# A change to a kernel

A Trainium2 kernel in raw Bass. Each change is traced through the code before it is run; then its result is given, and at the end why.

## The inputs

The reference program's inputs, by name, type and shape:

~~~text
x: float32 [3327, 128]
adj: float32 [3327, 3327]
L0_gnn_W: float32 [128, 128]
L0_gnn_b: float32 [128]
L1_gnn_Wq: float32 [1024, 128]
L1_gnn_Wk: float32 [1024, 128]
L1_gnn_Wv: float32 [1024, 128]
L1_gnn_Wo: float32 [128, 1024]
L2_gnn_W: float32 [128, 128]
L2_gnn_b: float32 [128]
L3_gnn_weight: float32 [128, 128]
L3_gnn_att_src: float32 [1, 128]
L3_gnn_att_dst: float32 [1, 128]
~~~

## The kernel

This version passes the check below. Parts that the changes do not touch are left out, as marked.

~~~python
from contextlib import ExitStack
import concourse.bass as bass
from concourse import mybir
F32 = mybir.dt.float32
F32R = mybir.dt.float32r
ALU = mybir.AluOpType
ACT = mybir.ActivationFunctionType
AX = mybir.AxisListType
P = 128
N = 3327
F = 128
BLOCKS = -(-N // P)
NP = BLOCKS * P
FULL = (BLOCKS - 1) * P
LAST = N - FULL
HALF = BLOCKS // 2
HEADS = 8
BATCHES = 128
QCOLS = HEADS * F
VG = HEADS + 1
SCALE = float(F) ** -0.5
EPS = 1e-5
BANK = 512
# ... lines 24 to 26 left out
SCORE_ROWS = KROWS + SPLITS
LOWER = P // 2
GROUPS = NP * P
VROWS = NP + 2
# ... lines 31 to 36 stand in the diff
DVE_SLOTS = 2
ADJ_PARTS = ((0, 7), (7, 13), (13, 19), (19, BLOCKS))
FINISH_AT = 9
HIGH, BOUND, ADJ_BOUND = 30.0, 40.0, 5.0
# ... lines 41 to 44 left out
class Chain:
    def __init__(self, eng, sem):
        self.eng, self.sem, self.n = eng, sem, 0
    def __call__(self, ins):
        self.n += 1
        ins.then_inc(self.sem, 1)
        self.eng.wait_ge(self.sem, self.n)
class Memory:
    def __init__(self, nc, stack):
        self.nc, self.stack, self.used = nc, stack, []
        stack.callback(self.clear)
    def clear(self):
        if self.used:
            self.nc.clear_and_free_semaphores(self.used)
            self.nc.all_engine_barrier()
    def sb(self, name, shape, dt=F32):
        return self.stack.enter_context(self.nc.sbuf_tensor(name, list(shape), dt))
    def sem(self, name):
        self.used.append(self.nc.alloc_semaphore(name))
        return self.used[-1]
    def sems(self, name, n):
        return [self.sem(f"{name}{k}") for k in range(n)]
def bcast(ap, n):
    p, a = ap.shape
    return ap.unsqueeze(2).to_broadcast([p, a, n])
def inverse_root(nc, link, root, tmp, value):
    v = nc.vector
    link(v.reciprocal(root, root))
    link(v.tensor_tensor(tmp, root, root, ALU.mult))
    link(v.tensor_tensor(tmp, tmp, value, ALU.mult))
    link(v.tensor_scalar(tmp, tmp, -0.5, 1.5, ALU.mult, ALU.add))
    link(v.tensor_tensor(root, root, tmp, ALU.mult))
def layer_norm(nc, dve, link, x, sq, norm):
    v = nc.vector
    stat, tmp, rstd = norm.stat, norm.tmp, norm.rstd
# ... lines 80 to 84 left out
    v.tensor_scalar(stat[:, :], stat[:, :], 1.0 / F, EPS, ALU.mult, ALU.add).then_inc(norm.var_ready, 1)
    dve.wait_ge(norm.root_ready, 1)
    inverse_root(nc, link, rstd[:, :], tmp[:, :], stat[:, :])
    v.tensor_tensor(x[:, :, :], x[:, :, :], bcast(rstd[:, :], F), ALU.mult).then_inc(norm.done, 1)
def layer_norm_root(nc, act, norm):
    act.wait_ge(norm.var_ready, 1)
    nc.scalar.activation(norm.rstd[:, :], norm.stat[:, :], ACT.Sqrt).then_inc(norm.root_ready, 1)
class Norm:
    def __init__(self, mem, name):
# ... lines 94 to 99 stand in the diff
        tail = mem.sb("o_tail", [VG, P])
        zeroed, ident_made, loaded = mem.sem("zeroed"), mem.sem("ident_made"), mem.sem("setup_loaded")
        block = stack.enter_context(nc.Block())
        @block.gpsimd
        def _(pool):
            nc.gpsimd.memset(keep.ident[:, :], 0.0).then_inc(ident_made, 1)
            pool.wait_ge(ident_made, 1)
            nc.gpsimd.affine_select(out=keep.ident[:, :], in_=keep.ident[:, :], compare_op=ALU.not_equal,
                                    fill=1.0, base=0, pattern=[[-1, P]],
                                    channel_multiplier=1).then_inc(ident_made, 1)
        @block.vector
        def _(dve):
            nc.vector.memset(keep.x[96:P, BLOCKS - 1, :], 0.0).then_inc(zeroed, 1)
            nc.vector.memset(tail[:, :], 1.0).then_inc(zeroed, 1)
            nc.vector.memset(keep.ones[:, :], 1.0)
        @block.sync
        def _(sp):
            sp.dma_start(keep.bias0[:, :], b0.partition_broadcast(P)).then_inc(loaded, LOAD)
            sp.dma_start(keep.bias2[:, :], b2.partition_broadcast(P)).then_inc(loaded, LOAD)
            sp.dma_start(keep.att_src[:, :], att_src[0].partition_broadcast(P)).then_inc(loaded, LOAD)
            sp.dma_start(keep.att_dst[:, :], att_dst.rearrange("a f -> f a")).then_inc(loaded, LOAD)
# ... lines 121 to 126 left out
def adjacency_phase(nc, keep, adj, adj_t):
    regular = adj[0:FULL].rearrange("(i p) m -> i p m", p=P)
    flat_t = adj_t.rearrange("i p j q -> i p (j q)")
    with ExitStack() as stack:
        mem = Memory(nc, stack)
        nat = [mem.sb(f"nat{b}", [P, NP]) for b in range(2)]
        tr = [mem.sb(f"tr{b}", [P, NP]) for b in range(2)]
        positive, floor, tmp = (mem.sb("row_" + x, [P, BLOCKS]) for x in ("positive", "floor", "tmp"))
        degrees, roots = mem.sem("degrees"), mem.sem("roots")
        loaded = mem.sems("adj_loaded", 2)
        padded, summed = mem.sem("adj_padded"), mem.sem("adj_summed")
        turned = mem.sems("half_turned", 2)
        copied = mem.sems("half_copied", 2)
        stored = mem.sems("adj_stored", 2)
        chain = mem.sem("adj_chain")
        block = stack.enter_context(nc.Block())
        @block.sync
        def _(sp):
            def load(i, b):
                sp.dma_start(nat[b][:, 0:N], regular[i]).then_inc(loaded[b], LOAD)
# ... lines 147 to 235 left out
        mem = Memory(nc, stack)
        w = mem.sb(name + "w", [P, F])
        w_t = mem.sb(name + "w_t", [P, F])
        x_t = mem.sb(name + "x_t", [P, BLOCKS, P])
        z = mem.sb(name + "z", [P, BLOCKS, F])
        tile = [mem.sb(f"{name}tile{b}", [P, BLOCKS, P]) for b in range(2)]
        tmp = [mem.sb(f"{name}tmp{b}", [P, F]) for b in range(2)]
        norm = Norm(mem, name)
        w_loaded, turned, copied = mem.sem(name + "w_loaded"), mem.sem(name + "turned"), mem.sem(name + "copied")
        projected, z_ready = mem.sem(name + "projected"), mem.sem(name + "z_ready")
        loaded, acc_ready = mem.sems(name + "loaded", 2), mem.sems(name + "acc_ready", 2)
        added, scaled, done = mem.sems(name + "added", 2), mem.sems(name + "scaled", 2), mem.sems(name + "done", 2)
        chain = mem.sem(name + "chain")
        ps = keep.ps
        w_col = NP
        acc = [ps[:, BANK * b:BANK * b + F] for b in range(2)]
        block = stack.enter_context(nc.Block())
        @block.sync
        def _(sp):
            sp.dma_start(w[:, :], weight).then_inc(w_loaded, LOAD)
            with sp.Fori(0, BLOCKS // 2) as t:
                for b in range(2):
                    sp.wait_ge(acc_ready[b], t)
                    sp.dma_start(tile[b][:, :, :].rearrange("p j q -> p (j q)"),
                                 flat_t[2 * t + b]).then_inc(loaded[b], LOAD)
# ... lines 261 to 323 left out
        def _(act):
            layer_norm_root(nc, act, norm)
def projection_phase(nc, keep, weights, parts_of, norms_of, v_ext):
    with ExitStack() as stack:
        mem = Memory(nc, stack)
        w = mem.sb("wqkv", [P, 3, HEADS, F])
        w_t = mem.sb("wqkv_t", [P, 3, HEADS, P])
        x_t = mem.sb("qkv_x_t", [P, NP])
        parts = [mem.sb(f"qk_parts{b}", [P, SPLITS, HEADS, P]) for b in range(PART_BUFS)]
        norm = [mem.sb(f"qk_norm{b}", [P, P]) for b in range(PART_BUFS)]
        square = [mem.sb(f"qk_square{b}", [P, HEADS, P]) for b in range(2)]
        v_rows = [mem.sb(f"v_rows{b}", [P, BANK, VG]) for b in range(2)]
        w_loaded, x_turned, w_turned = mem.sem("wqkv_loaded"), mem.sem("qkv_x_turned"), mem.sem("wqkv_turned")
        x_copied, w_copied, ones_set = mem.sem("qkv_x_copied"), mem.sem("wqkv_copied"), mem.sem("v_ones_set")
        projected, rounded, squared = mem.sem("qk_projected"), mem.sem("qk_rounded"), mem.sem("qk_squared")
        rested, normed = mem.sem("qk_rested"), mem.sem("qk_normed")
        stored = mem.sems("qk_stored", PART_BUFS)
        v_projected, v_copied, v_stored = mem.sem("v_projected"), mem.sem("v_copied"), mem.sems("v_stored", 2)
        ps = keep.ps
# ... lines 343 to 356 left out
        block = stack.enter_context(nc.Block())
# ... lines 358 to 442 left out
        def _(pool):
            for b in range(2):
                nc.gpsimd.memset(v_rows[b][:, :, HEADS:VG], 1.0).then_inc(ones_set, 1)
# ... lines 446 to 476 left out
        mem = Memory(nc, stack)
        nat = mem.sb("max_nat", [P, NP])
# ... lines 479 to 483 left out
        padded, loaded = mem.sem("max_padded"), mem.sems("max_loaded", 2)
# ... lines 485 to 487 left out
        ps = keep.ps
        pairs = BATCHES // 2
        blocks_of = [(j, min(4, 24 - j)) for j in range(0, 24, 4)] + [(24, 1), (25, 1)]
        block = stack.enter_context(nc.Block())
# ... lines 492 to 525 left out
        def _(pool):
            nc.gpsimd.memset(nat[:, N:NP], 0.0).then_inc(padded, 1)
        @block.scalar
        def _(act):
            act.wait_ge(padded, 1)
            with act.Fori(0, BLOCKS) as i:
                act.wait_ge(nat_loaded, (i + 1) * (3 * LOAD))
                nc.scalar.activation(nat[:, :], nat[:, :], ACT.Copy, scale=2.0 / SCALE).then_inc(nat_scaled, 1)
# ... lines 534 to 566 left out
        mem = Memory(nc, stack)
# ... lines 568 to 572 left out
        mosts, most_known, chain = mem.sem("b_mosts"), mem.sem("b_most_known"), mem.sem("b_chain")
        block = stack.enter_context(nc.Block())
        @block.sync
        def _(sp):
            sp.dma_start(k_len[:, :], k_norms[0:BATCHES * N].rearrange("(d n) -> d n", n=N)).then_inc(k_loaded, LOAD)
            sp.dma_start(q_len[:, :], q_norms[0:BATCHES * N].rearrange("(d n) -> d n", n=N)).then_inc(q_loaded, LOAD)
# ... lines 579 to 598 left out
        def _(act):
            act.wait_ge(squared, 1)
            nc.scalar.activation(q_len[:, :], q_len[:, :], ACT.Sqrt).then_inc(rooted, 1)
        @block.gpsimd
        def _(pool):
            pool.wait_ge(mosts, 2)
            nc.gpsimd.partition_all_reduce(all_most[:, :], most[:, :], P, bass.bass_isa.ReduceOp.max).then_inc(most_known, 1)
def shift_phase(nc, keep, top, q_shift):
    with ExitStack() as stack:
        mem = Memory(nc, stack)
        part = [mem.sb(f"s_part{s}", [P, NP]) for s in range(SPLITS)]
        rounded, rested, stored = mem.sem("s_rounded"), mem.sem("s_rested"), mem.sem("s_stored")
        block = stack.enter_context(nc.Block())
        @block.sync
        def _(sp):
            sp.wait_ge(rounded, 1)
            sp.dma_start(q_shift[0], part[0][:, :]).then_inc(stored, LOAD)
            sp.wait_ge(rested, 1)
            sp.dma_start(q_shift[1], part[1][:, :]).then_inc(stored, LOAD)
            sp.wait_ge(stored, SPLITS * LOAD)
        @block.vector
        def _(dve):
            v = nc.vector
            v.tensor_scalar(part[0][:, :].bitcast(F32R), top[:, :], -1.0, None, ALU.mult).then_inc(rounded, 1)
            dve.wait_ge(rounded, 1)
            v.scalar_tensor_tensor(out=part[1][:, :].bitcast(F32R), in0=top[:, :], scalar=-1.0,
                                   in1=part[0][:, :].bitcast(F32R), op0=ALU.mult, op1=ALU.subtract).then_inc(rested, 1)
def attention_phase(nc, keep, group, pool_blocks, adj_t, k_parts, q_parts, q_shift, v_ext, o_rows):
# ... lines 627 to 637 left out
    pairs = chunks * turns
# ... lines 639 to 665 left out
    half = width // 2
    tiles = [(LOWER, BANK, half), (0, 0, 0)]
    with ExitStack() as stack:
        mem = Memory(nc, stack)
        adj_c = mem.sb(name + "adj", [P, BLOCKS, width])
# ... lines 671 to 677 left out
        loaded, v_loaded, cleared = mem.sems(name + "loaded", 2), mem.sems(name + "v_loaded", 2), mem.sem(name + "cleared")
        scores_ready = mem.sems(name + "scores_ready", 2)
        factored, added, sums_exped, scores_exped, multiplied, batch_summed = (mem.sem(name + x) for x in (
            "factored", "added", "sums_exped", "scores_exped", "multiplied", "batch_summed"))
        acc_read, stored = mem.sem(name + "acc_read"), mem.sem(name + "stored")
        ps = keep.ps
        per_load = len(tiles) * (K_LOADS + Q_LOADS + 1) * LOAD
        per_store = 4 * LOAD
        acc = [ps[:, BANK * (6 + b):BANK * (6 + b) + acc_cols] for b in range(2)]
# ... lines 687 to 701 left out
        block = stack.enter_context(nc.Block())
        @block.sync
        def _(sp):
            def load(d, b, at):
                for row, _, begin in tiles:
                    cols = bass.ds(at + begin, half)
                    load_k(sp, k_tile[b], row, k_of[d], loaded[b])
                    load_q(sp, q_tile[b], row, half, q_of[d, :, cols], loaded[b])
                    sp.dma_start(q_tile[b][row + KROWS:row + SCORE_ROWS, :], shift_of[d, :, cols]
                                 ).then_inc(loaded[b], LOAD)
# ... lines 712 to 853 left out
        def _(pool):
            for b in range(2):
                nc.gpsimd.memset(k_tile[b][:, :], 1.0).then_inc(cleared, 1)
            if n_pool:
                with pool.Fori(0, chunks) as c:
                    with pool.Fori(0, turns) as t:
                        for k in range(units):
                            b, j = divmod(k, BLOCKS)
                            if by_pool[j]:
# ... lines 863 to 865 left out
                                nc.gpsimd.tensor_tensor(flat(k), flat(k), adj_c[:, j, :],
                                                        ALU.mult).then_inc(multiplied, 1)
        @block.vector
        def _(dve):
            v = nc.vector
            def finish(b, batch):
                dve.wait_ge(batch_summed, batch)
                v.tensor_copy(o_tile[b][:, :], acc[b]).then_inc(acc_read, 1)
            v.memset(ps[:, BANK * 6:], 1.0).then_inc(cleared, 1)
            dve.wait_ge(cleared, 3)
            with dve.Fori(0, chunks) as c:
                with dve.Fori(0, turns) as t:
                    for k in range(units):
# ... lines 879 to 882 left out
                        if not by_pool[j]:
                            dve.wait_ge(scores_ready[False], batch * n_dve + (dve_rank[j] + 1))
                            v.scalar_tensor_tensor(
                                out=halves(flat(k)), in0=score(j), scalar=SCALE / 2, in1=halves(adj_c[:, j, :]),
                                op0=ALU.mult, op1=ALU.add
                            ).then_inc(added, 1)
                        if j == FINISH_AT:
# ... lines 890 to 1054 stand in the diff
                pe.wait_ge(tau_ready, i + 1)
                for lo, to in ((0, 7 * BANK - NP), (7 * BANK - NP, DEN_COLS)):
                    for g in range(4):
                        ins = nc.tensor.matmul(ps[32 * g:32 * (g + 1), NP + lo:NP + to], ones[0:rows, :],
                                               tau[i % 2][0:rows, DEN_COLS * g + lo:DEN_COLS * g + to],
                                               start=begin, stop=end, skip_group_check=True)
                ins.then_inc(summed, 1)
                pe.wait_ge(both_ready, i + 1)
                for at in range(0, NP, BANK):
                    to = min(at + BANK, NP)
# ... lines 1065 to 1075 stand in the diff
            for k in range(rest // P):
# ... lines 1077 to 1104 stand in the diff
                nc.gpsimd.memset(nat[b][:, N:NP], 1.0).then_inc(padded, 1)
            nc.gpsimd.memset(den_of[:, :], 0.0).then_inc(padded, 1)
            nc.gpsimd.memset(ones[:, :], 1.0).then_inc(padded, 1)
        @block.vector
# ... lines 1109 to 1130 stand in the diff
                b, rows = i % 2, rows_of[i]
# ... lines 1132 to 1141 stand in the diff
                v.tensor_tensor(both[b][0:rows, :], tau[b][0:rows, :], nat_i[0:rows, :], ALU.mult).then_inc(both_ready, 1)
                if i >= 1:
# ... lines 1144 to 1162 stand in the diff
        self.x = mem.sb("x", [P, BLOCKS, F])
        self.ident = mem.sb("ident", [P, P])
        self.ones = mem.sb("ones", [P, 1])
        self.bias0, self.bias2 = mem.sb("bias0", [P, F]), mem.sb("bias2", [P, F])
        self.att_src, self.att_dst = mem.sb("att_src", [P, F]), mem.sb("att_dst", [P, 1])
        self.rowsum, self.absmax = mem.sb("rowsum", [P, BLOCKS]), mem.sb("absmax", [P, BLOCKS])
        self.deg0, self.deg2 = mem.sb("deg0", [P, BLOCKS]), mem.sb("deg2", [P, BLOCKS])
def program(nc, x, adj, w0, b0, wq, wk, wv, wo, w2, b2, w3, att_src, att_dst, out):
    def scratch(name, shape, dt=F32):
        return nc.dram_tensor(name, shape, dt).ap()
    adj_t = scratch("adj_t", (BLOCKS, P, BLOCKS, P))
# ... lines 1174 to 1176 left out
    v_ext, o_rows = scratch("v_ext", (2 * P, VROWS, VG)), scratch("o_rows", (VG, GROUPS))
    with ExitStack() as stack:
        keep = Kept(Memory(nc, stack))
# ... lines 1180 to 1191 left out
            shift_phase(nc, keep, top, q_shift)
        with nc.If(bounded < 1):
            for group in reversed(CHUNK_GROUPS):
                attention_phase(nc, keep, group, (), adj_t, k_parts, q_parts, q_shift, v_ext, o_rows)
# ... lines 1196 to 1204 stand in the diff
    import numpy as np
    import concourse.bacc as bacc
    from concourse.bass_utils import run_bass_kernel_spmd
    nc = bacc.Bacc("TRN2", target_bir_lowering=False, num_devices=1)
# ... lines 1209 to 1217 left out
~~~

## The check

Each version is built for the chip and then run in the instruction-level simulator with its race detector on. The run must end, and the outputs must be finite and agree with the reference within bounds. A version can fail by a data race, a semaphore race, a deadlock, NaN or inf, wrong values, a read of memory that it has not written, or a refusal by the build. The simulator fills memory that was never written with NaN and refuses most reads of bytes that still belong to an earlier tile.

## Change 1, to the kernel above

~~~diff
--- before.py
+++ after.py
@@ -31,6 +31,9 @@
 LOAD = 16
 PART_BUFS = 4
 EDGE_LOADS = 3
+TILE_BUFS = 3
+ACC_BUFS = 3
+O_BUFS = 6
 DEN_COLS = 6 * P
 LEAK = 0.2
 CHUNK_GROUPS = ((0, 2, 7), (14, 2, 6))
@@ -94,6 +97,37 @@
         self.stat, self.tmp, self.rstd = (mem.sb(f"{name}_{x}", [P, BLOCKS]) for x in ("stat", "tmp", "rstd"))
         self.var_ready, self.root_ready, self.done = (mem.sem(f"{name}_{x}") for x in (
             "var_ready", "root_ready", "norm_done"))
+class RowNorm:
+    def __init__(self, mem, name, group):
+        self.group = group
+        self.stats, self.moments = mem.sb(name + "_stats", [P, BLOCKS, 6]), mem.sb(name + "_moments", [P, BLOCKS, 2])
+        self.var, self.rstd, self.tmp = (mem.sb(f"{name}_{x}", [P, BLOCKS]) for x in ("var", "rstd", "tmp"))
+        self.var_ready, self.root_ready, self.normed = (mem.sem(f"{name}_{x}") for x in (
+            "var_ready", "root_ready", "normed"))
+    def blocks(self, t):
+        return range(self.group * t, self.group * (t + 1))
+    def columns(self, tile, t):
+        return tile[:, self.group * t:self.group * (t + 1)]
+    def moments_of(self, nc, link, x, t):
+        v, last = nc.vector, self.blocks(t)[-1]
+        for i in self.blocks(t):
+            ins = v.bn_stats(self.stats[:, i, :], x[:, i, :])
+        link(ins)
+        for i in self.blocks(t):
+            ins = v.bn_aggr(self.moments[:, i, :], self.stats[:, i, :])
+        link(ins)
+        var = self.moments[:, self.blocks(t)[0]:last + 1, 1:2].rearrange("p i a -> p (i a)")
+        v.tensor_scalar(self.columns(self.var, t), var, EPS, None, ALU.add).then_inc(self.var_ready, 1)
+    def root(self, nc, act, t):
+        act.wait_ge(self.var_ready, t + 1)
+        nc.scalar.activation(self.columns(self.rstd, t), self.columns(self.var, t), ACT.Sqrt).then_inc(self.root_ready, 1)
+    def scale(self, nc, dve, link, x, t):
+        dve.wait_ge(self.root_ready, t + 1)
+        inverse_root(nc, link, self.columns(self.rstd, t), self.columns(self.tmp, t), self.columns(self.var, t))
+        for i in self.blocks(t):
+            ins = nc.vector.tensor_scalar(x[:, i, :], x[:, i, :], self.moments[:, i, 0:1], self.rstd[:, i:i + 1],
+                                          ALU.subtract, ALU.mult)
+        ins.then_inc(self.normed, 1)
 def setup_phase(nc, keep, x_in, b0, b2, att_src, att_dst, o_rows):
     with ExitStack() as stack:
         mem = Memory(nc, stack)
@@ -890,165 +924,334 @@
                             finish(1 - b, batch)
             dve.wait_ge(stored, (chunks * BATCHES - 2) * per_store)
             finish(1, chunks * BATCHES)
-def output_phase(nc, keep, wo, o_rows):
+class Second:
+    def __init__(self, mem):
+        self.w = mem.sb("g2w", [P, F])
+        self.z = mem.sb("g2z", [P, BLOCKS, F])
+        self.tile = [mem.sb(f"g2tile{b}", [P, BLOCKS, P]) for b in range(TILE_BUFS)]
+        self.w_loaded, self.loaded = mem.sem("g2w_loaded"), mem.sems("g2loaded", TILE_BUFS)
+    def load(self, sp, adj_t, i):
+        b = i % TILE_BUFS
+        sp.dma_start(self.tile[b][:, :, :].rearrange("p j q -> p (j q)"), adj_t[i].rearrange("p j q -> p (j q)")
+                     ).then_inc(self.loaded[b], LOAD)
+class Edge:
+    def __init__(self, mem):
+        self.w, self.w_t = mem.sb("e_w", [P, F]), mem.sb("e_w_t", [P, F])
+        self.att, self.by_dst = mem.sb("e_att", [P, P]), mem.sb("e_by_dst", [P, P])
+        self.h = mem.sb("e_h", [P, BLOCKS, F])
+        self.dst = mem.sb("e_dst", [P, NP])
+        self.src = mem.sb("e_src", [P, BLOCKS])
+        self.nat = [mem.sb(f"e_nat{b}", [P, NP]) for b in range(EDGE_LOADS)]
+        self.w_loaded, self.loaded = mem.sem("e_w_loaded"), mem.sems("e_loaded", EDGE_LOADS)
+    def load(self, sp, adj, i):
+        b = i % EDGE_LOADS
+        if i < BLOCKS - 1:
+            sp.dma_start(self.nat[b][:, 0:N], adj[P * i:P * (i + 1)]).then_inc(self.loaded[b], LOAD)
+        else:
+            sp.dma_start(self.nat[b][0:112, 0:N], adj[FULL:FULL + 112]).then_inc(self.loaded[b], LOAD)
+            sp.dma_start(self.nat[b][112:LAST, 0:N], adj[FULL + 112:N]).then_inc(self.loaded[b], LOAD)
+def output_phase(nc, keep, wo, o_rows, adj_t, w2, second):
     x = keep.x
     rows = o_rows.rearrange("h (i r c) -> i r h c", r=P, c=P)
+    pairs = BLOCKS // 2
     with ExitStack() as stack:
         mem = Memory(nc, stack)
         w = mem.sb("wo", [P, P, HEADS])
         w_t = mem.sb("wo_t", [P, HEADS, F])
-        o = [mem.sb(f"o_rows{b}", [P, VG, P]) for b in range(2)]
+        o = [mem.sb(f"o_rows{b}", [P, VG, P]) for b in range(O_BUFS)]
         inv = [mem.sb(f"o_inv{b}", [P, P]) for b in range(2)]
         o_t = [mem.sb(f"o_t{b}", [P, HEADS, P]) for b in range(2)]
-        sq = mem.sb("wo_sq", [P, BLOCKS, F])
-        norm = Norm(mem, "wo")
+        x_t = [mem.sb(f"o_x_t{b}", [P, 2 * P]) for b in range(2)]
+        norm = RowNorm(mem, "wo", 2)
         w_loaded, w_turned, w_copied = mem.sem("wo_loaded"), mem.sem("wo_turned"), mem.sem("wo_copied")
-        loaded, inverted, scaled = mem.sems("o_loaded", 2), mem.sems("o_inverted", 2), mem.sems("o_scaled", 2)
-        turned, copied = mem.sems("o_turned", 2), mem.sems("o_copied", 2)
-        projected, added = mem.sems("o_projected", 2), mem.sems("o_added", 2)
+        loaded = mem.sems("o_loaded", O_BUFS)
+        inverted, scaled, turned, copied, projected, added = (mem.sem("o_" + n) for n in (
+            "inverted", "scaled", "turned", "copied", "projected", "added"))
+        x_turned, x_copied, xw_done, z_ready = (mem.sem("o_" + n) for n in ("x_turned", "x_copied", "xw_done", "z_ready"))
         chain = mem.sem("wo_chain")
         ps = keep.ps
+        x_bank, xw_bank = ps[:, 6 * BANK:6 * BANK + 2 * P], ps[:, 7 * BANK:7 * BANK + 2 * F]
         block = stack.enter_context(nc.Block())
         @block.sync
         def _(sp):
             sp.dma_start(w[:, :, :].rearrange("p c h -> p (c h)"), wo).then_inc(w_loaded, LOAD)
-            with sp.Fori(0, BLOCKS // 2) as t:
-                for b in range(2):
-                    sp.wait_ge(turned[b], t)
-                    sp.dma_start(o[b][:, :, :], rows[2 * t + b]).then_inc(loaded[b], LOAD)
+            for i in range(BLOCKS):
+                if i >= O_BUFS:
+                    sp.wait_ge(turned, i - O_BUFS + 1)
+                sp.dma_start(o[i % O_BUFS][:, :, :], rows[i]).then_inc(loaded[i % O_BUFS], LOAD)
+                if i == O_BUFS - 1:
+                    sp.dma_start(second.w[:, :], w2).then_inc(second.w_loaded, LOAD)
+                    for b in range(TILE_BUFS):
+                        second.load(sp, adj_t, b)
         @block.tensor
         def _(pe):
+            def turn_x(t):
+                pe.wait_ge(norm.normed, t + 1)
+                if t:
+                    pe.wait_ge(x_copied, t)
+                for b in range(2):
+                    ins = nc.tensor.transpose(x_bank[:, P * b:P * (b + 1)], x[:, 2 * t + b, :], keep.ident[:, :])
+                ins.then_inc(x_turned, 1)
+            def project(t):
+                pe.wait_ge(x_copied, t + 1)
+                if t:
+                    pe.wait_ge(z_ready, t)
+                for b in range(2):
+                    ins = nc.tensor.matmul(xw_bank[:, F * b:F * (b + 1)], x_t[t % 2][:, P * b:P * (b + 1)],
+                                           second.w[:, :], start=True, stop=True)
+                ins.then_inc(xw_done, 1)
             pe.wait_ge(w_loaded, LOAD)
             for h in range(HEADS):
                 ins = nc.tensor.transpose(ps[:, P * h:P * (h + 1)], w[:, :, h], keep.ident[:, :])
             ins.then_inc(w_turned, 1)
             pe.wait_ge(w_copied, 1)
-            with pe.Fori(0, BLOCKS // 2) as t:
-                for b in range(2):
-                    pe.wait_ge(scaled[b], t + 1)
-                    pe.wait_ge(copied[b], t)
+            pe.wait_ge(second.w_loaded, LOAD)
+            for t in range(pairs):
+                for i in (2 * t, 2 * t + 1):
+                    pe.wait_ge(scaled, i + 1)
+                    if i >= 2:
+                        pe.wait_ge(copied, i - 1)
                     for h in range(HEADS):
-                        at = QCOLS * b + P * h
-                        ins = nc.tensor.transpose(ps[:, at:at + P], o[b][:, h, :], keep.ident[:, :])
-                    ins.then_inc(turned[b], 1)
-                for b in range(2):
-                    pe.wait_ge(copied[b], t + 1)
-                    pe.wait_ge(added[b], t)
-                    at = BANK * (4 + b)
+                        at = QCOLS * (i % 2) + P * h
+                        ins = nc.tensor.transpose(ps[:, at:at + P], o[i % O_BUFS][:, h, :], keep.ident[:, :])
+                    ins.then_inc(turned, 1)
+                for i in (2 * t, 2 * t + 1):
+                    pe.wait_ge(copied, i + 1)
+                    if i >= 2:
+                        pe.wait_ge(added, i - 1)
+                    at = BANK * (4 + i % 2)
                     for h in range(HEADS):
-                        ins = nc.tensor.matmul(ps[:, at:at + F], o_t[b][:, h, :], w_t[:, h, :],
+                        ins = nc.tensor.matmul(ps[:, at:at + F], o_t[i % 2][:, h, :], w_t[:, h, :],
                                                start=h == 0, stop=h == HEADS - 1)
-                    ins.then_inc(projected[b], 1)
+                    ins.then_inc(projected, 1)
+                if t >= 1:
+                    turn_x(t - 1)
+                if t >= 2:
+                    project(t - 2)
+            turn_x(pairs - 1)
+            project(pairs - 2)
+            project(pairs - 1)
         @block.scalar
         def _(act):
-            act.wait_ge(w_copied, 1)
-            with act.Fori(0, BLOCKS // 2) as t:
-                for b in range(2):
-                    act.wait_ge(turned[b], t + 1)
-                    act.wait_ge(projected[b], t)
-                    nc.scalar.activation(o_t[b][:, :, :].rearrange("p h r -> p (h r)"),
-                                         ps[:, QCOLS * b:QCOLS * (b + 1)], ACT.Copy).then_inc(copied[b], 1)
-            layer_norm_root(nc, act, norm)
+            def copy_x(t):
+                act.wait_ge(x_turned, t + 1)
+                if t >= 2:
+                    act.wait_ge(xw_done, t - 1)
+                nc.scalar.activation(x_t[t % 2][:, :], x_bank, ACT.Copy).then_inc(x_copied, 1)
+            for t in range(pairs):
+                for i in (2 * t, 2 * t + 1):
+                    act.wait_ge(turned, i + 1)
+                    if i >= 2:
+                        act.wait_ge(projected, i - 1)
+                    nc.scalar.activation(o_t[i % 2][:, :, :].rearrange("p h r -> p (h r)"),
+                                         ps[:, QCOLS * (i % 2):QCOLS * (i % 2 + 1)], ACT.Copy).then_inc(copied, 1)
+                if t >= 1:
+                    copy_x(t - 1)
+                norm.root(nc, act, t)
+            copy_x(pairs - 1)
         @block.vector
         def _(dve):
             v = nc.vector
+            link = Chain(dve, chain)
+            def divide(i):
+                row = o[i % O_BUFS]
+                dve.wait_ge(loaded[i % O_BUFS], (i // O_BUFS + 1) * LOAD)
+                v.reciprocal(inv[i % 2][:, :], row[:, HEADS, :]).then_inc(inverted, 1)
+                dve.wait_ge(inverted, i + 1)
+                v.tensor_tensor(row[:, 0:HEADS, :], row[:, 0:HEADS, :],
+                                inv[i % 2][:, :].unsqueeze(1).to_broadcast([P, HEADS, P]), ALU.mult).then_inc(scaled, 1)
+            def scale_z(t):
+                dve.wait_ge(xw_done, t + 1)
+                v.tensor_tensor(second.z[:, 2 * t:2 * t + 2, :], xw_bank.rearrange("p (i f) -> p i f", f=F),
+                                bcast(keep.deg2[:, 2 * t:2 * t + 2], F), ALU.mult).then_inc(z_ready, 1)
             dve.wait_ge(w_turned, 1)
             v.tensor_copy(w_t[:, :, :].rearrange("p h f -> p (h f)"), ps[:, 0:QCOLS]).then_inc(w_copied, 1)
-            with dve.Fori(0, BLOCKS // 2) as t:
-                for b in range(2):
-                    dve.wait_ge(loaded[b], (t + 1) * LOAD)
-                    v.reciprocal(inv[b][:, :], o[b][:, HEADS, :]).then_inc(inverted[b], 1)
-                    dve.wait_ge(inverted[b], t + 1)
-                    v.tensor_tensor(o[b][:, 0:HEADS, :], o[b][:, 0:HEADS, :],
-                                    inv[b][:, :].unsqueeze(1).to_broadcast([P, HEADS, P]),
-                                    ALU.mult).then_inc(scaled[b], 1)
-                for b in range(2):
-                    x_i = x[:, bass.ds(2 * t + b, 1), :].rearrange("p a f -> p (a f)")
-                    dve.wait_ge(projected[b], t + 1)
-                    v.tensor_tensor(x_i, ps[:, BANK * (4 + b):BANK * (4 + b) + F], x_i, ALU.add).then_inc(added[b], 1)
-            for b in range(2):
-                dve.wait_ge(added[b], BLOCKS // 2)
-            layer_norm(nc, dve, Chain(dve, chain), x, sq, norm)
-def edge_phase(nc, keep, adj, weight, out):
-    regular = adj[0:FULL].rearrange("(i p) m -> i p m", p=P)
-    x = keep.x
+            divide(0)
+            divide(1)
+            for t in range(pairs):
+                if t + 1 < pairs:
+                    divide(2 * t + 2)
+                    divide(2 * t + 3)
+                for i in (2 * t, 2 * t + 1):
+                    dve.wait_ge(projected, i + 1)
+                    at = BANK * (4 + i % 2)
+                    v.tensor_tensor(x[:, i, :], ps[:, at:at + F], x[:, i, :], ALU.add).then_inc(added, 1)
+                dve.wait_ge(added, 2 * t + 2)
+                norm.moments_of(nc, link, x, t)
+                norm.scale(nc, dve, link, x, t)
+                if t >= 2:
+                    scale_z(t - 2)
+            scale_z(pairs - 2)
+            scale_z(pairs - 1)
+def second_phase(nc, keep, adj_t, adj, w3, second, edge):
+    x, deg, bias = keep.x, keep.deg2, keep.bias2
+    pairs = BLOCKS // 2
     with ExitStack() as stack:
         mem = Memory(nc, stack)
-        w, w_t = mem.sb("e_w", [P, F]), mem.sb("e_w_t", [P, F])
-        x_t = mem.sb("e_x_t", [P, NP])
-        h = mem.sb("e_h", [P, BLOCKS, F])
-        dst = mem.sb("e_dst", [P, NP])
-        att, by_dst = mem.sb("e_att", [P, P]), mem.sb("e_by_dst", [P, P])
-        src, low_src = mem.sb("e_src", [P, BLOCKS]), mem.sb("e_low_src", [P, BLOCKS])
+        tmp = [mem.sb(f"g2tmp{b}", [P, F]) for b in range(2)]
+        x_t = [mem.sb(f"g2x_t{b}", [P, 2 * P]) for b in range(2)]
+        by_src = [mem.sb(f"g2by_src{b}", [P, 2, F]) for b in range(2)]
+        norm = RowNorm(mem, "g2", 2)
+        acc_ready, added, scaled, done = (mem.sem("g2" + n) for n in ("acc_ready", "added", "scaled", "done"))
+        att_set, w_turned, w_copied, by_dst_done, by_dst_copied = (mem.sem("g2" + n) for n in (
+            "att_set", "w_turned", "w_copied", "by_dst_done", "by_dst_copied"))
+        x_turned, x_copied, h_done, h_copied, by_src_set, src_summed = (mem.sem("g2" + n) for n in (
+            "x_turned", "x_copied", "h_done", "h_copied", "by_src_set", "src_summed"))
+        chain = mem.sem("g2chain")
+        ps = keep.ps
+        acc = [ps[:, BANK * b:BANK * b + F] for b in range(ACC_BUFS)]
+        x_bank, h_bank, dst_bank = (ps[:, BANK * b:BANK * b + 2 * P] for b in (ACC_BUFS, ACC_BUFS + 1, ACC_BUFS + 2))
+        w_bank = ps[:, BANK * 7:BANK * 7 + P]
+        block = stack.enter_context(nc.Block())
+        @block.sync
+        def _(sp):
+            sp.dma_start(edge.w[:, :], w3).then_inc(edge.w_loaded, LOAD)
+            for i in range(TILE_BUFS, BLOCKS):
+                sp.wait_ge(acc_ready, i - TILE_BUFS + 1)
+                second.load(sp, adj_t, i)
+            for b in range(EDGE_LOADS):
+                edge.load(sp, adj, b)
+        @block.tensor
+        def _(pe):
+            def turn_x(t):
+                pe.wait_ge(norm.normed, t + 1)
+                if t:
+                    pe.wait_ge(x_copied, t)
+                for b in range(2):
+                    ins = nc.tensor.transpose(x_bank[:, P * b:P * (b + 1)], x[:, 2 * t + b, :], keep.ident[:, :])
+                ins.then_inc(x_turned, 1)
+            def project(t):
+                pe.wait_ge(x_copied, t + 1)
+                if t:
+                    pe.wait_ge(h_copied, 2 * t)
+                for b in range(2):
+                    nc.tensor.matmul(h_bank[:, F * b:F * (b + 1)], x_t[t % 2][:, P * b:P * (b + 1)], edge.w_t[:, :],
+                                     start=True, stop=True)
+                nc.tensor.matmul(dst_bank, edge.by_dst[:, :], x_t[t % 2][:, :], start=True, stop=True).then_inc(h_done, 1)
+            for i in range(BLOCKS):
+                b, t = i % TILE_BUFS, i // 2
+                pe.wait_ge(second.loaded[b], (i // TILE_BUFS + 1) * LOAD)
+                if i >= ACC_BUFS:
+                    pe.wait_ge(added, i - ACC_BUFS + 1)
+                for j in range(BLOCKS):
+                    ins = nc.tensor.matmul(acc[i % ACC_BUFS], second.tile[b][:, j, :], second.z[:, j, :],
+                                           start=j == 0, stop=j == BLOCKS - 1)
+                ins.then_inc(acc_ready, 1)
+                if i == 0:
+                    pe.wait_ge(edge.w_loaded, LOAD)
+                    nc.tensor.transpose(w_bank, edge.w[:, :], keep.ident[:, :]).then_inc(w_turned, 1)
+                elif i == 1:
+                    pe.wait_ge(att_set, 1)
+                    pe.wait_ge(w_copied, 1)
+                    nc.tensor.matmul(w_bank, edge.w[:, :], edge.att[:, :], start=True, stop=True).then_inc(by_dst_done, 1)
+                elif i == 3:
+                    pe.wait_ge(by_dst_copied, 1)
+                if i % 2 and t >= 1:
+                    turn_x(t - 1)
+                if i % 2 and t >= 2:
+                    project(t - 2)
+            project(pairs - 2)
+            turn_x(pairs - 1)
+            project(pairs - 1)
+        @block.scalar
+        def _(act):
+            def copy_x(t):
+                act.wait_ge(x_turned, t + 1)
+                if t >= 2:
+                    act.wait_ge(h_done, t - 1)
+                nc.scalar.activation(x_t[t % 2][:, :], x_bank, ACT.Copy).then_inc(x_copied, 1)
+            def copy_h(t):
+                act.wait_ge(h_done, t + 1)
+                nc.scalar.activation(edge.h[:, 2 * t:2 * t + 2, :].rearrange("p i f -> p (i f)"), h_bank, ACT.Copy
+                                     ).then_inc(h_copied, 1)
+                nc.scalar.activation(edge.dst[:, 2 * P * t:2 * P * (t + 1)], dst_bank, ACT.Copy).then_inc(h_copied, 1)
+            for t in range(pairs):
+                if t >= 1:
+                    copy_x(t - 1)
+                if t >= 2:
+                    copy_h(t - 2)
+                norm.root(nc, act, t)
+            copy_h(pairs - 2)
+            copy_x(pairs - 1)
+            copy_h(pairs - 1)
+        @block.vector
+        def _(dve):
+            v = nc.vector
+            link = Chain(dve, chain)
+            def sum_src(t):
+                dve.wait_ge(h_copied, 2 * t + 2)
+                v.tensor_tensor(by_src[t % 2][:, :, :], edge.h[:, 2 * t:2 * t + 2, :],
+                                keep.att_src[:, :].unsqueeze(1).to_broadcast([P, 2, F]), ALU.mult).then_inc(by_src_set, 1)
+                dve.wait_ge(by_src_set, t + 1)
+                v.reduce_sum(edge.src[:, 2 * t:2 * t + 2], by_src[t % 2][:, :, :], AX.X).then_inc(src_summed, 1)
+            v.tensor_copy(edge.att[:, :], keep.att_dst[:, :].to_broadcast([P, P])).then_inc(att_set, 1)
+            for i in range(BLOCKS):
+                b, t = i % 2, i // 2
+                dve.wait_ge(acc_ready, i + 1)
+                v.tensor_tensor(tmp[b][:, :], acc[i % ACC_BUFS], second.z[:, i, :], ALU.add).then_inc(added, 1)
+                dve.wait_ge(added, i + 1)
+                v.scalar_tensor_tensor(out=tmp[b][:, :], in0=tmp[b][:, :], scalar=deg[:, i:i + 1], in1=bias[:, :],
+                                       op0=ALU.mult, op1=ALU.add).then_inc(scaled, 1)
+                dve.wait_ge(scaled, i + 1)
+                v.scalar_tensor_tensor(out=x[:, i, :], in0=tmp[b][:, :], scalar=0.0, in1=x[:, i, :],
+                                       op0=ALU.max, op1=ALU.add).then_inc(done, 1)
+                if i == 0:
+                    dve.wait_ge(w_turned, 1)
+                    v.tensor_copy(edge.w_t[:, :], w_bank).then_inc(w_copied, 1)
+                if b == 0:
+                    continue
+                dve.wait_ge(done, i + 1)
+                norm.moments_of(nc, link, x, t)
+                norm.scale(nc, dve, link, x, t)
+                if t == 0:
+                    dve.wait_ge(by_dst_done, 1)
+                    v.tensor_copy(edge.by_dst[:, :], w_bank).then_inc(by_dst_copied, 1)
+                if t >= 3:
+                    sum_src(t - 3)
+            for t in range(pairs - 3, pairs):
+                sum_src(t)
+def edge_phase(nc, keep, adj, out, edge):
+    x, h, dst, src, nat = keep.x, edge.h, edge.dst, edge.src, edge.nat
+    with ExitStack() as stack:
+        mem = Memory(nc, stack)
+        low_src = mem.sb("e_low_src", [P, BLOCKS])
         ones = mem.sb("e_ones", [P, 32])
-        nat = [mem.sb(f"e_nat{b}", [P, NP]) for b in range(EDGE_LOADS)]
-        edge = [mem.sb(f"e_edge{b}", [P, NP]) for b in range(2)]
+        edges = [mem.sb(f"e_edge{b}", [P, NP]) for b in range(2)]
         tau = [mem.sb(f"e_tau{b}", [P, NP]) for b in range(2)]
         both = [mem.sb(f"e_both{b}", [P, NP]) for b in range(2)]
-        sq = both[0][:, :].rearrange("p (i f) -> p i f", f=F)
-        z_t = edge[0]
+        z_t = edges[0]
         rest = NP - 4 * DEN_COLS
         den_of = mem.sb("e_den_of", [P, rest])
         den_rows = mem.sb("e_den_rows", [P, DEN_COLS])
         den = mem.sb("e_den", [P, BLOCKS])
-        norm = Norm(mem, "e")
-        w_loaded, x_turned, w_turned, x_copied, w_copied = (mem.sem("e_" + s) for s in (
-            "w_loaded", "x_turned", "w_turned", "x_copied", "w_copied"))
-        att_set, by_dst_done, h_done, h_copied, dst_done, dst_copied = (mem.sem("e_" + s) for s in (
-            "att_set", "by_dst_done", "h_done", "h_copied", "dst_done", "dst_copied"))
+        norm = RowNorm(mem, "e", BLOCKS // 2)
         padded, chain, src_ready = mem.sem("e_padded"), mem.sem("e_chain"), mem.sem("e_src_ready")
-        loaded = mem.sems("e_loaded", EDGE_LOADS)
         cut, exped, tau_ready, both_ready, rest_added = (mem.sem("e_" + s) for s in (
             "cut", "exped", "tau_ready", "both_ready", "rest_added"))
         summed, weighed = mem.sem("e_summed"), mem.sem("e_weighed")
-        z_copied, z_turned, den_copied, den_turned = (mem.sem("e_" + s) for s in (
-            "z_copied", "z_turned", "den_copied", "den_turned"))
+        z_copied, z_turned, den_copied, den_turned, joined = (mem.sem("e_" + s) for s in (
+            "z_copied", "z_turned", "den_copied", "den_turned", "joined"))
         out_stored = mem.sem("e_out_stored")
         ps = keep.ps
-        w_ps = by_dst_ps = ps[:, 7 * BANK:7 * BANK + P]
         half = 4 * BANK
         rows_of = [P] * (BLOCKS - 1) + [LAST]
         block = stack.enter_context(nc.Block())
         @block.sync
         def _(sp):
-            sp.dma_start(w[:, :], weight).then_inc(w_loaded, LOAD)
-            for i in range(BLOCKS):
-                b = i % EDGE_LOADS
-                if i >= EDGE_LOADS:
-                    sp.wait_ge(both_ready, i - EDGE_LOADS + 1)
-                if i < BLOCKS - 1:
-                    sp.dma_start(nat[b][:, 0:N], regular[i]).then_inc(loaded[b], LOAD)
-                else:
-                    sp.dma_start(nat[b][0:112, 0:N], adj[FULL:FULL + 112]).then_inc(loaded[b], LOAD)
-                    sp.dma_start(nat[b][112:LAST, 0:N], adj[FULL + 112:N]).then_inc(loaded[b], LOAD)
-            sp.wait_ge(norm.done, 1)
-            sp.dma_start(out[0:FULL].rearrange("(i p) f -> p i f", p=P), x[:, 0:BLOCKS - 1, :]
+            for i in range(EDGE_LOADS, BLOCKS):
+                sp.wait_ge(both_ready, i - EDGE_LOADS + 1)
+                edge.load(sp, adj, i)
+            mid = BLOCKS // 2
+            sp.wait_ge(norm.normed, 1)
+            sp.dma_start(out[0:P * mid].rearrange("(i p) f -> p i f", p=P), x[:, 0:mid, :]).then_inc(out_stored, LOAD)
+            sp.wait_ge(norm.normed, 2)
+            sp.dma_start(out[P * mid:FULL].rearrange("(i p) f -> p i f", p=P), x[:, mid:BLOCKS - 1, :]
                          ).then_inc(out_stored, LOAD)
             sp.dma_start(out[FULL:FULL + 112], x[0:112, BLOCKS - 1, :]).then_inc(out_stored, LOAD)
             sp.dma_start(out[FULL + 112:N], x[112:LAST, BLOCKS - 1, :]).then_inc(out_stored, LOAD)
-            sp.wait_ge(out_stored, 3 * LOAD)
+            sp.wait_ge(out_stored, 4 * LOAD)
         @block.tensor
         def _(pe):
-            for i in range(BLOCKS):
-                ins = nc.tensor.transpose(ps[:, P * i:P * (i + 1)], x[:, i, :], keep.ident[:, :])
-            ins.then_inc(x_turned, 1)
-            pe.wait_ge(w_loaded, LOAD)
-            nc.tensor.transpose(w_ps, w[:, :], keep.ident[:, :]).then_inc(w_turned, 1)
-            pe.wait_ge(att_set, 1)
-            pe.wait_ge(w_copied, 1)
-            nc.tensor.matmul(by_dst_ps, w[:, :], att[:, :], start=True, stop=True).then_inc(by_dst_done, 1)
-            pe.wait_ge(x_copied, 2)
-            for i in range(BLOCKS):
-                ins = nc.tensor.matmul(ps[:, P * i:P * (i + 1)], x_t[:, P * i:P * (i + 1)], w_t[:, :],
-                                       start=True, stop=True)
-            ins.then_inc(h_done, 1)
-            pe.wait_ge(w_copied, 2)
-            pe.wait_ge(h_copied, 2)
-            for at in range(0, NP, BANK):
-                end = min(at + BANK, NP)
-                ins = nc.tensor.matmul(ps[:, at:end], by_dst[:, :], x_t[:, at:end], start=True, stop=True)
-            ins.then_inc(dst_done, 1)
-            pe.wait_ge(dst_copied, 1)
             pe.wait_ge(padded, EDGE_LOADS + 2)
             for i in range(BLOCKS):
                 rows, begin, end = rows_of[i], i == 0, i == BLOCKS - 1
@@ -1065,11 +1268,7 @@
                     ins = nc.tensor.matmul(ps[:, at:to], h[0:rows, i, :], both[i % 2][0:rows, at:to],
                                            start=begin and to < NP, stop=end, skip_group_check=True)
                 ins.then_inc(weighed, 1)
-            pe.wait_ge(z_copied, 2)
             pe.wait_ge(den_copied, 1)
-            for i in range(BLOCKS):
-                ins = nc.tensor.transpose(ps[:, P * i:P * (i + 1)], z_t[:, P * i:P * (i + 1)], keep.ident[:, :])
-            ins.then_inc(z_turned, 1)
             for k in range(DEN_COLS // P):
                 nc.tensor.transpose(ps[:, NP + P * k:NP + P * (k + 1)], den_rows[:, P * k:P * (k + 1)], keep.ident[:, :])
             pe.wait_ge(rest_added, BLOCKS)
@@ -1077,28 +1276,25 @@
                 ins = nc.tensor.matmul(ps[:, NP + k + 1:NP + k + 2], den_of[:, P * k:P * (k + 1)], keep.ones[:, :],
                                        start=True, stop=True)
             ins.then_inc(den_turned, 1)
+            pe.wait_ge(z_copied, 2)
+            for i in range(BLOCKS):
+                nc.tensor.transpose(ps[:, P * i:P * (i + 1)], z_t[:, P * i:P * (i + 1)], keep.ident[:, :]
+                                    ).then_inc(z_turned, 1)
         @block.scalar
         def _(act):
             a = nc.scalar
-            act.wait_ge(x_turned, 1)
-            a.activation(x_t[:, 0:half], ps[:, 0:half], ACT.Copy).then_inc(x_copied, 1)
-            act.wait_ge(h_done, 1)
-            flat_h = h[:, :, :].rearrange("p i f -> p (i f)")
-            a.activation(flat_h[:, 0:half], ps[:, 0:half], ACT.Copy).then_inc(h_copied, 1)
-            act.wait_ge(dst_done, 1)
-            a.activation(dst[:, :], ps[:, 0:NP], ACT.Copy).then_inc(dst_copied, 1)
-            act.wait_ge(dst_copied, 1)
             act.wait_ge(src_ready, 1)
             for i in range(BLOCKS):
                 if i >= 2:
                     act.wait_ge(tau_ready, i - 1)
-                a.activation(edge[i % 2][:, :], dst[:, :], ACT.Relu, bias=src[:, i:i + 1]).then_inc(cut, 1)
+                a.activation(edges[i % 2][:, :], dst[:, :], ACT.Relu, bias=src[:, i:i + 1]).then_inc(cut, 1)
                 act.wait_ge(cut, i + 1)
-                a.activation(edge[i % 2][:, :], edge[i % 2][:, :], ACT.Exp, bias=low_src[:, i:i + 1],
+                a.activation(edges[i % 2][:, :], edges[i % 2][:, :], ACT.Exp, bias=low_src[:, i:i + 1],
                              scale=1.0 - LEAK).then_inc(exped, 1)
             act.wait_ge(weighed, BLOCKS)
             a.activation(z_t[:, 0:half], ps[:, 0:half], ACT.Copy).then_inc(z_copied, 1)
-            layer_norm_root(nc, act, norm)
+            for t in range(2):
+                norm.root(nc, act, t)
         @block.gpsimd
         def _(pool):
             for b in range(EDGE_LOADS):
@@ -1109,22 +1305,7 @@
         def _(dve):
             v = nc.vector
             link = Chain(dve, chain)
-            v.tensor_copy(att[:, :], keep.att_dst[:, :].to_broadcast([P, P])).then_inc(att_set, 1)
-            dve.wait_ge(x_turned, 1)
-            v.tensor_copy(x_t[:, half:NP], ps[:, half:NP]).then_inc(x_copied, 1)
-            dve.wait_ge(w_turned, 1)
-            v.tensor_copy(w_t[:, :], w_ps).then_inc(w_copied, 1)
-            dve.wait_ge(by_dst_done, 1)
-            v.tensor_copy(by_dst[:, :], by_dst_ps).then_inc(w_copied, 1)
-            dve.wait_ge(h_done, 1)
-            flat_h = h[:, :, :].rearrange("p i f -> p (i f)")
-            v.tensor_copy(flat_h[:, half:NP], ps[:, half:NP]).then_inc(h_copied, 1)
-            dve.wait_ge(h_copied, 2)
-            link(v.tensor_tensor(sq, h[:, :, :], keep.att_src[:, :].unsqueeze(1).to_broadcast([P, BLOCKS, F]),
-                                 ALU.mult))
-            link(v.reduce_sum(src[:, :], sq, AX.X))
             v.tensor_scalar(low_src[:, :], src[:, :], LEAK, None, ALU.mult).then_inc(src_ready, 1)
-            dve.wait_ge(src_ready, 1)
             dve.wait_ge(padded, EDGE_LOADS + 2)
             loads = [0] * EDGE_LOADS
             for i in range(BLOCKS):
@@ -1132,10 +1313,10 @@
                 nat_i = nat[i % EDGE_LOADS]
                 loads[i % EDGE_LOADS] += LOAD * (1 + (i == BLOCKS - 1))
                 dve.wait_ge(exped, i + 1)
-                dve.wait_ge(loaded[i % EDGE_LOADS], loads[i % EDGE_LOADS])
+                dve.wait_ge(edge.loaded[i % EDGE_LOADS], loads[i % EDGE_LOADS])
                 if i >= 2:
                     dve.wait_ge(summed, i - 1)
-                v.tensor_tensor(tau[b][0:rows, :], edge[b][0:rows, :], nat_i[0:rows, :], ALU.mult).then_inc(tau_ready, 1)
+                v.tensor_tensor(tau[b][0:rows, :], edges[b][0:rows, :], nat_i[0:rows, :], ALU.mult).then_inc(tau_ready, 1)
                 dve.wait_ge(tau_ready, i + 1)
                 if i >= 2:
                     dve.wait_ge(weighed, i - 1)
@@ -1144,19 +1325,24 @@
                     dve.wait_ge(rest_added, i)
                 v.tensor_tensor(den_of[0:rows, :], den_of[0:rows, :], tau[b][0:rows, 4 * DEN_COLS:NP], ALU.add
                                 ).then_inc(rest_added, 1)
+            dve.wait_ge(summed, BLOCKS)
+            v.tensor_copy(den_rows[:, :], ps[:, NP:8 * BANK]).then_inc(den_copied, 1)
             dve.wait_ge(weighed, BLOCKS)
-            dve.wait_ge(summed, BLOCKS)
             v.tensor_copy(z_t[:, half:NP], ps[:, half:NP]).then_inc(z_copied, 1)
-            v.tensor_copy(den_rows[:, :], ps[:, NP:8 * BANK]).then_inc(den_copied, 1)
             dve.wait_ge(den_turned, 1)
             turned = ps[:, NP:8 * BANK].rearrange("p (k c) -> p c k", c=P)[:, 0:P:32, :]
             link(v.reciprocal(den[:, 0:4 * DEN_COLS // P].rearrange("p (g k) -> p g k", g=4), turned))
             link(v.reciprocal(den[:, 4 * DEN_COLS // P:BLOCKS], ps[:, NP + 1:NP + 1 + rest // P]))
-            dve.wait_ge(z_turned, 1)
-            z = ps[:, 0:NP].rearrange("p (i f) -> p i f", f=F)
-            link(v.tensor_tensor(sq, z, bcast(den[:, :], F), ALU.mult))
-            link(v.tensor_tensor(x[:, :, :], sq, x[:, :, :], ALU.add))
-            layer_norm(nc, dve, link, x, sq, norm)
+            for t in range(2):
+                dve.wait_ge(z_turned, min(-(-(norm.blocks(t)[-1] + 1) // 4) * 4, BLOCKS))
+                for i in norm.blocks(t):
+                    v.scalar_tensor_tensor(out=x[:, i, :], in0=ps[:, P * i:P * (i + 1)], scalar=den[:, i:i + 1],
+                                           in1=x[:, i, :], op0=ALU.mult, op1=ALU.add).then_inc(joined, 1)
+                dve.wait_ge(joined, norm.blocks(t)[-1] + 1)
+                norm.moments_of(nc, link, x, t)
+                if t:
+                    norm.scale(nc, dve, link, x, 0)
+            norm.scale(nc, dve, link, x, 1)
 class Kept:
     def __init__(self, mem):
         self.ps = mem.stack.enter_context(mem.nc.psum_tensor("ps", [P, 8 * BANK], F32))
@@ -1196,9 +1382,13 @@
         with nc.Else():
             for group in reversed(CHUNK_GROUPS):
                 attention_phase(nc, keep, group, POOL_BLOCKS, adj_t, k_parts, q_parts, q_shift, v_ext, o_rows)
-        output_phase(nc, keep, wo, o_rows)
-        gcn_phase(nc, keep, adj_t, w2, keep.deg2, keep.bias2, False)
-        edge_phase(nc, keep, adj, w3, out)
+        with ExitStack() as tail:
+            edge = Edge(Memory(nc, tail))
+            with ExitStack() as layer:
+                second = Second(Memory(nc, layer))
+                output_phase(nc, keep, wo, o_rows, adj_t, w2, second)
+                second_phase(nc, keep, adj_t, adj, w3, second, edge)
+            edge_phase(nc, keep, adj, out, edge)
 INPUTS = ("x", "adj", "L0_gnn_W", "L0_gnn_b", "L1_gnn_Wq", "L1_gnn_Wk", "L1_gnn_Wv", "L1_gnn_Wo", "L2_gnn_W",
           "L2_gnn_b", "L3_gnn_weight", "L3_gnn_att_src", "L3_gnn_att_dst")
 def kernel(**inputs):
~~~

### Trace

1. Hunks in order.
- Constants: TILE_BUFS=3, ACC_BUFS=3, O_BUFS=6.
- RowNorm: bn_stats/bn_aggr moments, var, rstd and tmp by column group, with three semaphores.
- Second and Edge: SBUF buffers and load semaphores that outlive one phase.
- output_phase: unrolled, six o buffers, x transposes in bank 6, xw in bank 7, z scaled there.
- second_phase: acc in banks 0-2, x/h/dst in banks 3/4/5, w in bank 7; nat prefetch.
- edge_phase: front part removed; den copied after `summed` alone; den turned before `z_copied`; `z_turned` counts per block; normalization in two halves.
- program: nested ExitStacks.

2. Space. With NP*4 = 13312 bytes, Edge is about 68.7 KB and Second about 53.8 KB. The output phase holds 4096+4096+27648+1024+8192+2048+1144 = 48248, and kept tensors are near 16 KB. The total is near 187 KB against about 213 KB usable. Space is fine.

3. Output loads. Does `loaded[i % O_BUFS]` ever carry two DMAs in flight? Load 6 waits `turned >= 1`; block 0 was turned after `scaled >= 1`, itself after the first load's 16. So there is one DMA in flight per semaphore. `second.w` is issued at i=5, before any wait on sp, so the PE wait for it cannot stall. The adj_t tiles go to their own buffers.

4. DVE reuse of inv. `divide(2)` rewrites inv[0], which the multiply of divide(0) read. Before it, DVE waited `inverted >= 2`, raised by a later instruction of the same strict FIFO; the multiply precedes that one. That orders it.

5. Output pipeline, t=0: turned 1,2; copied 1,2; projected 1,2; added 2; root(0); normed 1. t=1: turn_x(0) needs normed 1, and ACT's copy_x(0) comes before root(1). t=2: project(0) needs x_copied 1, and scale_z(0) needs xw_done 1. At t=12, project(10) needs z_ready 10 from scale_z(9) at t=11. Afterwards turn_x(12) needs x_copied 12, from copy_x(11); project(11) needs z_ready 11; project(12) needs 12. No cycle. Banks: o transposes use 0-3, projections 4 and 5, x 6, xw 7; each rewrite waits for its copy (`copied, i - 1`, `added, i - 1`, `x_copied, t`, `z_ready, t`).

6. RowNorm. Are moments read too early? `link(ins)` on the last bn_stats covers earlier ones in the FIFO, and likewise bn_aggr. `var_ready` leads to Sqrt, `root_ready`, then inverse_root on the same columns. The two pointer scalars are both fp32. Each buffer is written under its name before its read.

7. second_phase. Tile load 3 waits `acc_ready >= 1`. acc[i%3] waits `added >= i-2`, so acc 0 is free for i=3. At i=0 DVE waits w_turned, issued after acc 0. At i=1 PE waits att_set and w_copied, both already reachable. by_dst is copied at t=0, before PE's i=3. At i=5 project(0) runs; copy_h(0) happens in ACT's t=2 before root(2), so DVE's scale(2) can go on. At t=12, copy_h(10) needs project(10), which needs h_copied 20 from copy_h(9) at t=11. The tail project(11), turn_x(12), project(12) meets copy_h(11), copy_x(12), copy_h(12). No deadlock. sum_src covers 0..9, then 10..12. h and dst fill 13*256 = 3328 columns.

8. tmp and by_src: tmp[b] is rewritten two blocks later, after a wait on a later DVE instruction; by_src[t%2] likewise after `by_src_set`. Ordered.

9. Prefetched nat: DMA writes columns 0:N, gpsimd memsets N:NP. The bytes are disjoint, and edge.loaded is not cleared until the outer tail exits. The removed `src_ready` wait on DVE leaves ACT's own wait for low_src; src itself comes from the previous block.

10. edge_phase, main loop. BLOCKS=26, so NP=3328=6.5*BANK. Bank 6 holds columns 3072:3584: the last 256 weighed columns and the first 256 den columns. On the last trip PE does the den matmuls, raises `summed` to 26, waits `both_ready, 26`, then issues weighed matmuls, the last into ps[:, 3072:3328], then raises `weighed`.

11. New DVE end: `dve.wait_ge(summed, BLOCKS)` then `v.tensor_copy(den_rows[:, :], ps[:, NP:8 * BANK])`. This reads 3328:4096, thus bank 6 on all partitions. Is anything between it and PE's last write to bank 6? DVE has only waited `weighed >= 24` and `rest_added`. The wait for `weighed, BLOCKS` now follows the copy. So DVE reads bank 6 with PE's final matmul into bank 6 unordered. The bytes differ, but the Trainium skill's PSUM page says a TensorE write and a VectorE access in the same bank and quadrant collide whatever the addresses.

12. Next, PE waits only `den_copied, 1` and transposes into ps[:, NP + P*k], with k=0,1 in bank 6. DVE meanwhile, after `weighed 26`, runs `v.tensor_copy(z_t[:, half:NP], ps[:, half:NP])`, reading 2048:3328, bank 6 included. PE's `wait_ge(z_copied, 2)` was moved behind these transposes. Nothing orders the two. Both start near the end of the last weighed matmul, so overlap is quite possible here.

13. A third place: PE's z transposes for i=24,25 write bank 6 while DVE's reciprocals read `turned` and ps[:, NP+1:...] after `den_turned`. With `z_copied` already 2, PE goes straight on; no wait on the reciprocals exists.

14. Is the z read closed? For t=0 the last block is 12, and ceil(13/4)*4=16 gives `z_turned >= 16`, so bank 3 is complete before the read. For t=1 it waits 26. This protects banks 0-3 and the rest, but not bank 6 in steps 11 to 13.

15. Rest of the tail: `joined` reaches 13, then 26; ACT does root(0), root(1); scale 0 precedes scale 1; the sync stores wait `normed` 1 and 2, and four stores match `4 * LOAD`. Values should be right where no collision strikes.

16. Weighing: the front phases close by their waits. The edge tail leaves three unordered PE/DVE pairs on bank 6, first the den_rows copy against the last weighed matmul. The bytes are disjoint, so only a bank-level check or a real collision would expose them. The forecast is a data race by PSUM bank conflict.

Verdict before the run: it fails with a data race (chance of passing: 27 in 100).

### Result

The version failed with a data race.

~~~text
PsumBankConflict: PSUM bank conflict (core 0): PE WRITE(ps) and the earlier DVE READ(ps) both use PSUM bank 6, partitions 0-31, and nothing orders them: the earlier instruction is DVE instruction #10583 and engine PE is only synchronized with DVE instructions through #10581.
Prior Instruction I-16389 : DVE TensorCopy wait:S[e_summed]>=26 out=[dt.float32@e_den_rows_set:[[768, 128], [1, 768]]] in=[dt.float32@ps_set+3328:[[4096, 128], [1, 768]]]  update:S[e_den_copied]++1
Current Instruction I-15999 :  PE Matmult out=[dt.float32@ps_set+3072:[[4096, 128], [1, 256]]] in=[dt.float32@e_both1_set+3072:[[3328, 127], [1, 256]], dt.float32@e_h_set+3200:[[3328, 127], [1, 128]]] start_tensor_calc=False stop_tensor_calc=True tile_size=(128, 128) tile_position=(0, 0)  update:S[e_weighed]++1
~~~

## Trying a fix

Step 11 found it: DVE #10583, the `e_den_rows` copy waiting only `e_summed` >= 26, reads from 3328, and the PE matmul writes 256 columns from 3072, both bank 6. Steps 12 and 13 hold too, so three pairs need ordering: copy order and a `den_read` wait supply it.

~~~diff
--- before.py
+++ after.py
@@ -1230,6 +1230,6 @@
             "cut", "exped", "tau_ready", "both_ready", "rest_added"))
         summed, weighed = mem.sem("e_summed"), mem.sem("e_weighed")
-        z_copied, z_turned, den_copied, den_turned, joined = (mem.sem("e_" + s) for s in (
-            "z_copied", "z_turned", "den_copied", "den_turned", "joined"))
+        z_copied, z_turned, den_copied, den_turned, den_read, joined = (mem.sem("e_" + s) for s in (
+            "z_copied", "z_turned", "den_copied", "den_turned", "den_read", "joined"))
         out_stored = mem.sem("e_out_stored")
         ps = keep.ps
@@ -1279,4 +1279,6 @@
             pe.wait_ge(z_copied, 2)
             for i in range(BLOCKS):
+                if P * i == 6 * BANK:
+                    pe.wait_ge(den_read, 2)
                 nc.tensor.transpose(ps[:, P * i:P * (i + 1)], z_t[:, P * i:P * (i + 1)], keep.ident[:, :]
                                     ).then_inc(z_turned, 1)
@@ -1327,11 +1329,12 @@
                                 ).then_inc(rest_added, 1)
             dve.wait_ge(summed, BLOCKS)
-            v.tensor_copy(den_rows[:, :], ps[:, NP:8 * BANK]).then_inc(den_copied, 1)
             dve.wait_ge(weighed, BLOCKS)
             v.tensor_copy(z_t[:, half:NP], ps[:, half:NP]).then_inc(z_copied, 1)
+            v.tensor_copy(den_rows[:, :], ps[:, NP:8 * BANK]).then_inc(den_copied, 1)
             dve.wait_ge(den_turned, 1)
             turned = ps[:, NP:8 * BANK].rearrange("p (k c) -> p c k", c=P)[:, 0:P:32, :]
-            link(v.reciprocal(den[:, 0:4 * DEN_COLS // P].rearrange("p (g k) -> p g k", g=4), turned))
-            link(v.reciprocal(den[:, 4 * DEN_COLS // P:BLOCKS], ps[:, NP + 1:NP + 1 + rest // P]))
+            v.reciprocal(den[:, 0:4 * DEN_COLS // P].rearrange("p (g k) -> p g k", g=4), turned).then_inc(den_read, 1)
+            v.reciprocal(den[:, 4 * DEN_COLS // P:BLOCKS], ps[:, NP + 1:NP + 1 + rest // P]).then_inc(den_read, 1)
+            dve.wait_ge(den_read, 2)
             for t in range(2):
                 dve.wait_ge(z_turned, min(-(-(norm.blocks(t)[-1] + 1) // 4) * 4, BLOCKS))
~~~

Both DVE copies now follow `weighed` 26. `den_copied` comes from the later copy in DVE's FIFO, so it also covers the z read of bank 6. Block 24 starts at column 3072, where PE waits for both reciprocals; those need only `den_turned`, raised earlier, so no cycle arises. One semaphore is added. A fault hidden in the two-half normalization remains possible, but its counts of 13 and 26 agree. Chance of passing: 88 in 100.

The patched version passed the check.

The pass confirms that the patched order satisfies the check; the patched version was not run on a chip. The patch cures the fault with real orderings. It gives up the denominator copy ahead of the `weighed` wait, while PE still need not wait for ACT's `z_t` copy before the denominator transposes. The bank 7 columns, 3584:4096, could still be copied after `summed` alone. No hunk was tested alone, so the `den_read` wait is not proven necessary by a run.

## Why change 1 failed

The deciding rule comes from the Trainium skill's PSUM page: TensorE and VectorE must not use one bank and quadrant at once, whatever the bytes. Change 1 moved the `den_rows` copy, which reads bank 6, ahead of DVE's wait for `weighed`, so nothing orders it against PE's last matmul into that bank. Before the change both waits, `weighed` and `summed`, stood ahead of both DVE copies, `z_copied` ahead of PE's transposes, and `den_turned` after the last of them. On a chip, overlap raises `PSUM_COLLISION` and mostly corrupts the colliding read. Whether the accesses overlap in time was not run.

The trace in hindsight. Steps 10 and 11 decided it and hold: 3328 lies inside bank 6.

The failing run settles step 11 only. Steps 12 and 13 name two further pairs that no run reports; both follow from the printed waits. The patched version orders the first by raising `den_copied` on the later DVE copy, and the second by the `den_read` wait at column 3072. Its pass closes the doubts of steps 3 to 10 and 14 for the simulator only. Step 2's "kept tensors are near 16 KB" holds: the SBUF tensors of the printed `Kept` class come to 15784 bytes per partition before any padding.

To carry over. When a wait between two of TensorE, VectorE and ScalarE is moved later or removed because the PSUM columns are disjoint, divide the first and last fp32 column of each range by 512 and check whether both ranges touch one bank in a shared 32-partition quadrant. If they do, the two accesses still need an order. Do so for each access that the wait used to cover, on both engines.
